# A change to a kernel

A Trainium2 kernel in Tile for eight cores. Each change is traced through the code before it is run; then its result is given, and at the end why.

## The inputs

From the reference program:

~~~python
kernel_name = 'mk_seq_preln_d1_jaxref_r4_86093f'
~~~

The reference program's inputs, by name, type and shape, before any split over the cores:

~~~text
L0_attn_hidden_states: bfloat16 [2, 2048, 256]
L0_attn_Wq: bfloat16 [256, 256]
L0_attn_bq: bfloat16 [256]
L0_attn_Wk: bfloat16 [256, 256]
L0_attn_bk: bfloat16 [256]
L0_attn_Wv: bfloat16 [256, 256]
L0_attn_bv: bfloat16 [256]
L0_attn_Ws: bfloat16 [256, 256]
L0_attn_bs: bfloat16 [256]
L0_ffn_Wg: bfloat16 [256, 8]
L0_ffn_bg: bfloat16 [8]
L0_ffn_W1: bfloat16 [8, 256, 1024]
L0_ffn_b1: bfloat16 [8, 1024]
L0_ffn_W2: bfloat16 [8, 1024, 256]
L0_ffn_b2: bfloat16 [8, 256]
~~~

## The kernel

This version passes the check below.

~~~python
import numpy as np
import concourse.bass as bass
from concourse import mybir
from concourse.masks import make_identity
from concourse.kernels.custom_comms.mesh import tile_mesh_allgather_device
BF = mybir.dt.bfloat16
F32 = mybir.dt.float32
I32 = mybir.dt.int32
AF = mybir.ActivationFunctionType
ALU = mybir.AluOpType
AX = mybir.AxisListType
ET = mybir.EngineType
EPS = 1e-5
NE = 8
def input_shard_spec():
    return {"L0_attn_hidden_states": (None, ("core_a", "core_b", "hbm"), None)}
def kernel(tc, ins, outs):
    nc = tc.nc
    x = ins["L0_attn_hidden_states"]
    out = outs[0]
    V, S, T, G, SY = nc.vector, nc.scalar, nc.tensor, nc.gpsimd, nc.sync
    from contextlib import ExitStack
    es = ExitStack()
    const = es.enter_context(tc.sbuf_pool(name="const", bufs=1))
    work = es.enter_context(tc.sbuf_pool(name="work", bufs=2))
    ppool = es.enter_context(tc.sbuf_pool(name="probs", bufs=4))
    psC = es.enter_context(tc.psum_pool(name="psC", bufs=1))
    psM = es.enter_context(tc.psum_pool(name="psM", bufs=2))
    psS = es.enter_context(tc.psum_pool(name="psS", bufs=2))
    def misc(shape, dt=F32):
        return psM.tile(shape, dt, tag="m", name="m")
    def score_tile(shape=(128, 2, 512), dt=F32):
        return psS.tile(list(shape), dt, tag="sc", name="sc")
    es.enter_context(tc.manual_schedule(engines={ET.PE, ET.Activation, ET.SP}))
    def after(inst, other, cls=mybir.DependencyClass.NoSync):
        tc.add_manual_dep(
            inst.ins, other.ins.name,
            mybir.DependencyInfo(cls, mybir.DependencyReason.DATA),
            reason="keeps the first exchange ahead")
    wraw = {}
    xt = [const.tile([128, 2, 256], BF, name=f"xt{b}") for b in range(2)]
    def load_x(b):
        SY.dma_start(out=xt[b][:], in_=x[b].rearrange("(p j) d -> p j d", j=2))
    def load_w(n, eng):
        t = const.tile([128, 2, 256], BF, name="raw" + n)
        eng.dma_start(out=t[:], in_=ins["L0_attn_" + n].rearrange("(a p) e -> p a e", p=128))
        wraw[n] = t
    load_x(0)
    load_w("Wk", S)
    ident = const.tile([128, 128], BF, name="ident")
    identf = const.tile([128, 128], F32, name="identf")
    make_identity(nc, ident[:])
    KA = [[const.tile([128, 8, 256], BF, name=f"KA{b}{r}") for r in range(2)] for b in range(2)]
    VA = [[const.tile([128, 8, 2, 8, 18], BF, name=f"VA{b}{r}") for r in range(2)] for b in range(2)]
    flat = lambda t: t[:].rearrange("p r f -> p r f") if len(t.shape) == 3 else t[:].rearrange("p r j h d -> p r (j h d)")
    cm = tc.collective(replica_groups=[list(range(8))], shared_outs=[flat(t) for b in range(2) for t in KA[b] + VA[b]], sems=8)
    cc = cm.__enter__()
    vraw = const.tile([8, 128], BF, name="vraw")
    V.memset(vraw[:], 0.0)
    for i, n in enumerate(("L0_attn_bk", "L0_attn_bq", "L0_attn_bs")):
        G.dma_start(out=vraw[2 * i : 2 * i + 2, :], in_=ins[n].rearrange("(a p) -> a p", p=128))
    load_w("Wv", SY)
    load_w("Wq", S)
    load_w("Ws", SY)
    load_x(1)
    hm = np.zeros((128, 12), np.float32)
    for p in range(128):
        hm[p, (p // 16) % 4] = 1.0
    hm[:, 4:12] = np.arange(8)
    hmask = const.tile([128, 12], F32, name="hmask")
    SY.dma_start(out=hmask[:], in_=nc.inline_tensor(hm, name="hm")[:])
    vl = [const.tile([128, 2, 2, 8, 18], BF, name=f"vl{b}") for b in range(2)]
    kl = [const.tile([128, 2, 256], BF, name=f"kl{b}") for b in range(2)]
    for b in range(2):
        V.memset(vl[b][:, :, :, :, 16:18], 1.0)
    w1 = [const.tile([128, 2, 1024], BF, name=f"w1_{e}") for e in range(NE)]
    w2 = [const.tile([128, 8, 256], BF, name=f"w2_{e}") for e in range(NE)]
    vecs = const.tile([128, 128], BF, name="vecs")
    bv_bc = const.tile([128, 256], BF, name="bv_bc")
    bg_bc = const.tile([128, NE], BF, name="bg_bc")
    wg_bf = const.tile([128, 2, NE], BF, name="wg_bf")
    b2 = const.tile([NE, 256], BF, name="b2")
    xr = const.tile([128, 4, 256], F32, name="xr")
    wg = const.tile([128, 2, NE], F32, name="wg")
    def late_loads():
        SY.dma_start(out=vecs[0:64, :], in_=ins["L0_ffn_b1"].rearrange("e (c p) -> (e c) p", p=128))
        SY.dma_start(out=bv_bc[:], in_=ins["L0_attn_bv"][:].partition_broadcast(128))
        SY.dma_start(out=bg_bc[:], in_=ins["L0_ffn_bg"][:].partition_broadcast(128))
        SY.dma_start(out=wg_bf[:], in_=ins["L0_ffn_Wg"].rearrange("(a p) e -> p a e", p=128))
        SY.dma_start(out=b2[:], in_=ins["L0_ffn_b2"][:, :])
        for c in range(4):
            G.tensor_tensor(xr[:, c, :], xt[c // 2][:, c % 2, :], bv_bc[:], ALU.add)
        G.tensor_copy(wg[:], wg_bf[:])
    def weight_loads(behind):
        for e in range(NE):
            i = SY.dma_start(out=w1[e][:], in_=ins["L0_ffn_W1"][e].rearrange("(a p) f -> p a f", p=128))
            if e == 0:
                after(i, behind, mybir.DependencyClass.Sync)
        for e in range(NE):
            SY.dma_start(out=w2[e][:], in_=ins["L0_ffn_W2"][e].rearrange("(c p) d -> p c d", p=128))
    warm = const.tile([128, 1], F32, name="warm")
    epst = const.tile([128, 1], F32, name="epst")
    V.memset(warm[:], 1.0)
    V.memset(epst[:], EPS)
    S.activation(warm[:], warm[:], AF.Sqrt)
    def rstd_of(mv, n, tag):
        ve = work.tile([128, n], F32, tag=tag + "ve", name="ve")
        V.tensor_scalar(ve[:], mv[:, :, 1], EPS, None, ALU.add)
        sh = work.tile([128, n], I32, tag=tag + "sh", name="sh")
        V.tensor_scalar(sh[:], ve[:].bitcast(I32), 1, None, ALU.logical_shift_right)
        yi = work.tile([128, n], I32, tag=tag + "yi", name="yi")
        V.tensor_scalar(yi[:], sh[:], -1.0, float(0x5F3759DF), ALU.mult, ALU.add)
        y = yi[:].bitcast(F32)
        for it in range(2):
            t = work.tile([128, n], F32, tag=tag + "t", name="t")
            V.tensor_tensor(t[:], ve[:], y, ALU.mult)
            V.scalar_tensor_tensor(t[:], t[:], -0.5, y, ALU.mult, ALU.mult)
            y2 = work.tile([128, n], F32, tag=tag + f"y{it}", name="y2")
            V.scalar_tensor_tensor(y2[:], t[:], 1.5, y, ALU.add, ALU.mult)
            y = y2[:]
        return y
    xnT = [const.tile([128, 2, 256], BF, name=f"xnT{b}") for b in range(2)]
    def ln(b):
        st = work.tile([128, 2, 6], F32, tag="st", name="st")
        mv = work.tile([128, 2, 2], F32, tag="mv", name="mv")
        for j in range(2):
            V.bn_stats(st[:, j, :], xt[b][:, j, :])
        for j in range(2):
            V.bn_aggr(mv[:, j, :], st[:, j, :])
        sd = work.tile([128, 2], F32, tag="sd", name="sd")
        S.activation(sd[:], mv[:, :, 1], AF.Sqrt, bias=epst[:])
        rs = work.tile([128, 2], F32, tag="rs", name="rs")
        V.reciprocal(rs[:], sd[:])
        xn = work.tile([128, 2, 256], BF, tag="xn", name="xn")
        for j in range(2):
            V.tensor_scalar(xn[:, j, :], xt[b][:, j, :], mv[:, j, 0:1], rs[:, j : j + 1], ALU.subtract, ALU.mult)
        return xn
    def prep_tr(b, xn):
        ps = misc([128, 2, 256], BF)
        for j in range(2):
            for eb in range(2):
                T.transpose(ps[:, eb, j * 128 : (j + 1) * 128], xn[:, j, eb * 128 : (eb + 1) * 128], ident[:])
        V.tensor_copy(xnT[b][:], ps[:])
    def prep_k(b):
        ps = misc([128, 2, 256])
        for rt in range(2):
            for eb in range(2):
                T.matmul(ps[:, rt, :], wT["Wk"][:, eb, rt * 128 : (rt + 1) * 128], xnT[b][:, eb, :], start=eb == 0, stop=eb == 1)
        S.activation(kl[b][:, 0, :], ps[:, 0, :], AF.Identity, bias=bk[:, 0:1])
        V.tensor_scalar(kl[b][:, 1, :], ps[:, 1, :], bk[:, 1:2], None, ALU.add)
    def prep_v(b):
        ps = misc([128, 2, 256])
        for j in range(2):
            for eb in range(2):
                T.matmul(ps[:, j, :], xnT[b][:, eb, j * 128 : (j + 1) * 128], wT["Wv"][:, eb, :], start=eb == 0, stop=eb == 1)
        for rt in range(2):
            V.tensor_copy(vl[b][:, rt, :, :, 0:16], ps[:, :, rt * 128 : (rt + 1) * 128].rearrange("p j (h d) -> p j h d", d=16))
    def exchange(i, dst, src):
        inc = cc.remote_dma_broadcast_einops(flat(dst), src, remote_sem=cc.sems[i], repeat="R p f -> S p R f")
        cc.wait_inc(cc.sems[i], inc, acquire=[flat(dst)])
    def send_k(b, r):
        exchange(4 * b + r, KA[b][r], kl[b][:, r, :])
    def send_v(b, r):
        exchange(4 * b + 2 + r, VA[b][r], vl[b][:, r].rearrange("p j h d -> p (j h d)"))
    qx, qps, qth = {}, {}, {}
    def prep_q_mm(c):
        ps = misc([128, 4, 128])
        for k, n in enumerate(("Wq", "Ws")):
            for rt in range(2):
                for eb in range(2):
                    T.matmul(ps[:, 2 * k + rt, :], wT[n][:, eb, rt * 128 : (rt + 1) * 128], xnT[c // 2][:, eb, (c % 2) * 128 : (c % 2 + 1) * 128], start=eb == 0, stop=eb == 1)
        qps[c] = ps
    def prep_q_act(c):
        ps = qps[c]
        th = work.tile([128, 2, 128], F32, tag="th", name="th", bufs=1)
        for rt in range(2):
            S.activation(th[:, rt, :], ps[:, 2 + rt, :], AF.Tanh, bias=hbs[:, rt : rt + 1], scale=0.5)
        q1 = work.tile([128, 2, 128], BF, tag="q1", name="q1")
        qm = work.tile([128, 2, 4, 128], BF, tag="qm", name="qm", bufs=1)
        t = work.tile([128, 2, 4, 128], BF, tag="qx", name="qx", bufs=4)
        s1 = work.tile([128, 2, 128], BF, tag="s1", name="s1")
        for rt in range(2):
            V.tensor_scalar(q1[:, rt, :], ps[:, rt, :], bq[:, rt : rt + 1], None, ALU.add)
        for j in range(4):
            V.tensor_scalar(qm[:, :, j, :], q1[:], hmask[:, j : j + 1], None, ALU.mult)
        for rt in range(2):
            V.tensor_scalar(s1[:, rt, :], th[:, rt, :], 0.05, 1.0, ALU.mult, ALU.add)
            last = V.tensor_tensor(t[:, rt], qm[:, rt], s1[:, rt : rt + 1, :].to_broadcast([128, 4, 128]), ALU.mult)
        qx[c] = t
        return last
    slots = [(c, g, j, rt) for c in range(4) for rt in range(2) for g in range(8) for j in range(2)]
    sc_tiles, p_tiles, accs = {}, {}, {}
    def emit_scores(k):
        c, g, j, rt = slots[k]
        ps = score_tile()
        for rg in range(2):
            sl = slice(64 * rg, 64 * rg + 64)
            T.matmul(ps[:, rg, :], KA[c // 2][rt][sl, g, j * 128 : (j + 1) * 128], qx[c][sl, rt, :, :], start=True, stop=True)
        sc_tiles[k] = ps
    def emit_exp(k):
        p = ppool.tile([128, 2, 512], BF, tag="p", name="p")
        S.activation(p[:], sc_tiles.pop(k)[:], AF.Exp, scale=0.25)
        p_tiles[k] = p
    def emit_ctx(k):
        c, g, j, rt = slots[k]
        if k % 32 == 0:
            accs[c] = [psC.tile([128, 16, 17], F32, tag=f"acc{h}", name=f"acc{h}") for h in range(2)]
        p = p_tiles.pop(k)
        for rg in range(2):
            for jj in range(4):
                h = rt * 8 + rg * 4 + jj
                for hf in range(2):
                    sl = slice(64 * hf, 64 * hf + 64)
                    last = T.matmul(
                        accs[c][hf][:, h, :],
                        p[sl, rg, jj * 128 : (jj + 1) * 128],
                        VA[c // 2][rt][sl, g, j, h - 8 * rt, 0:17],
                        start=(k % 32 == 0 and rg == 0 and jj == 0),
                        stop=(k % 32 == 31 and rg == 1 and jj == 3),
                        skip_group_check=True,
                    )
        return last
    x2, x2n, xm, xf, wt, acc, hpre, lg = {}, {}, {}, {}, {}, {}, {}, {}
    def post_norm(c):
        a0, a1 = accs.pop(c)
        cs = work.tile([128, 16, 17], F32, tag="cs", name="cs", bufs=1)
        V.tensor_copy(cs[:], a0[:])
        V.tensor_tensor(cs[:], cs[:], a1[:], ALU.add)
        rc = work.tile([128, 16], F32, tag="rc", name="rc")
        V.reciprocal(rc[:], cs[:, :, 16])
        t = work.tile([128, 16, 16], F32, tag="x2", name="x2")
        V.tensor_tensor(t[:], cs[:, :, 0:16], rc[:].unsqueeze(2).to_broadcast([128, 16, 16]), ALU.mult)
        tf = t[:].rearrange("p h d -> p (h d)")
        V.tensor_tensor(tf, tf, xr[:, c, :], ALU.add)
        x2[c] = tf
        st = work.tile([128, 6], F32, tag="st2", name="st2")
        V.bn_stats(st[:], tf)
        mv = work.tile([128, 1, 2], F32, tag="mv2", name="mv2")
        V.bn_aggr(mv[:, 0, :], st[:])
        rs = rstd_of(mv[:], 1, "m")
        n = work.tile([128, 256], F32, tag="x2n", name="x2n", bufs=1)
        V.tensor_scalar(n[:], tf, mv[:, 0, 0:1], rs[:, 0:1], ALU.subtract, ALU.mult)
        x2n[c] = n
    def post_tr(c):
        ps = misc([128, 2, 128])
        for eb in range(2):
            T.transpose(ps[:, eb, :], x2n[c][:, eb * 128 : (eb + 1) * 128], identf[:])
        f = work.tile([128, 2, 128], F32, tag="xf", name="xf")
        V.tensor_copy(f[:], ps[:])
        b = work.tile([128, 2, 128], BF, tag="xm", name="xm")
        V.tensor_copy(b[:], f[:])
        xf[c], xm[c] = f, b
    def gate_mm(c):
        ps = misc([128, NE])
        for eb in range(2):
            T.matmul(ps[:], xf[c][:, eb, :], wg[:, eb, :], start=eb == 0, stop=eb == 1)
        l = work.tile([128, NE], F32, tag="l", name="l")
        V.tensor_tensor(l[:], ps[:], bg_bc[:], ALU.add)
        m8 = work.tile([128, 8], F32, tag="m8", name="m8")
        V.max(m8[:], l[:])
        nmd = work.tile([128, 1], F32, tag="nmd", name="nmd")
        V.tensor_scalar(nmd[:], m8[:, 0:1], m8[:, 1:2], -0.5, ALU.add, ALU.mult)
        ix = work.tile([128, 8], mybir.dt.uint32, tag="ix", name="ix")
        V.max_index(ix[:], m8[:], l[:])
        fx = work.tile([128, 2], F32, tag="fx", name="fx")
        V.tensor_copy(fx[:], ix[:, 0:2])
        mk = work.tile([128, NE], F32, tag="mk", name="mk")
        V.tensor_scalar(mk[:], hmask[:, 4:12], fx[:, 0:1], 0.5, ALU.is_equal, ALU.mult)
        mk2 = work.tile([128, NE], F32, tag="mk2", name="mk2")
        V.tensor_scalar(mk2[:], hmask[:, 4:12], fx[:, 1:2], 0.5, ALU.is_equal, ALU.mult)
        V.tensor_tensor(mk[:], mk[:], mk2[:], ALU.add)
        lg[c] = (l, nmd, mk)
    def gate_act(c):
        l, nmd, mk = lg[c]
        ex = work.tile([128, NE], F32, tag="ex", name="ex")
        S.activation(ex[:], l[:], AF.Tanh, bias=nmd[:])
        w = const.tile([128, NE], F32, name=f"w{c}")
        V.scalar_tensor_tensor(w[:], ex[:], 1.0, mk[:], ALU.add, ALU.mult)
        wt[c] = w
    def post_b2(c):
        ps = misc([NE, 128])
        T.transpose(ps[:], wt[c][:], identf[:])
        wb = work.tile([NE, 128], BF, tag="wb", name="wb")
        V.tensor_copy(wb[:], ps[:])
        lg[c] = wb
    def post_b2b(c):
        ps2 = misc([128, 256])
        T.matmul(ps2[:], lg[c][:], b2[:], start=True, stop=True)
        a = const.tile([128, 256], F32, name=f"accum{c}")
        V.tensor_tensor(a[:], ps2[:], x2[c], ALU.add)
        acc[c] = a
    def w1_half(c, e, hf, full=False):
        if e == 0 and (hf == 0):
            hpre[c] = work.tile([128, NE, 8, 128], BF, tag="hpre", name="hpre", bufs=2)
        n = 8 if full else 4
        ps = score_tile((128, 8, 128)) if full else misc([128, 4, 128])
        f0 = 0 if full else hf * 4
        for f in range(n):
            for eb in range(2):
                T.matmul(ps[:, f, :], w1[e][:, eb, (f0 + f) * 128 : (f0 + f + 1) * 128], xm[c][:, eb, :], start=eb == 0, stop=eb == 1)
        V.tensor_tensor(
            hpre[c][:, e, f0 : f0 + n, :], ps[:],
            b1T[:, e * 8 + f0 : e * 8 + f0 + n].unsqueeze(2).to_broadcast([128, n, 128]), ALU.add)
    def gelu(c, e, n=2):
        v = hpre[c][:, e : e + n, :, :]
        S.activation(v, v, AF.Gelu)
    obs = {}
    def w2_exp(c, e):
        ps = misc([128, 256])
        for f in range(8):
            T.matmul(ps[:], hpre[c][:, e, f, :], w2[e][:, f, :], start=f == 0, stop=f == 7)
        dst = acc[c]
        if e == NE - 1:
            dst = obs[c] = work.tile([128, 256], BF, tag="ob", name="ob")
        V.scalar_tensor_tensor(dst[:], ps[:], wt[c][:, e : e + 1], acc[c][:], ALU.mult, ALU.add)
    every = const.tile([128, 4, 8, 256], BF, name="every")
    outv = out.rearrange("b (r p j) d -> b j p r d", r=8, j=2)
    def send(c):
        tile_mesh_allgather_device(tc, every[:, c, :, :], obs[c][:], "R p f -> S p R f", replica_groups=[list(range(8))])
        SY.dma_start(out=outv[c // 2, c % 2], in_=every[:, c, :, :])
    wT = {}
    def weight_T(n, eng):
        ps = score_tile((128, 2, 256), BF)
        for rb in range(2):
            for eb in range(2):
                T.transpose(ps[:, eb, rb * 128 : (rb + 1) * 128], wraw[n][:, rb, eb * 128 : (eb + 1) * 128], ident[:])
        t = const.tile([128, 2, 256], BF, name=n + "T")
        (S.copy if eng is S else V.tensor_copy)(t[:], ps[:])
        wT[n] = t
    xn0 = ln(0)
    weight_T("Wk", S)
    ps = misc([128, 8], BF)
    T.transpose(ps[:], vraw[:], ident[0:8, 0:8])
    vT = const.tile([128, 8], F32, name="vT")
    S.copy(vT[:], ps[:])
    bk, bq = vT[:, 0:2], vT[:, 2:4]
    prep_tr(0, xn0)
    prep_k(0)
    send_k(0, 0)
    weight_T("Wv", S)
    prep_v(0)
    send_v(0, 0)
    send_k(0, 1)
    send_v(0, 1)
    hbs = const.tile([128, 2], F32, name="hbs")
    V.tensor_scalar(hbs[:], vT[:, 4:6], 0.5, None, ALU.mult)
    xn1 = ln(1)
    weight_T("Wq", S)
    weight_T("Ws", V)
    prep_q_mm(0)
    S.activation(warm[:], warm[:], AF.Exp)
    prep_q_act(0)
    prep_tr(1, xn1)
    prep_k(1)
    for r in range(2):
        send_k(1, r)
    prep_v(1)
    for r in range(2):
        send_v(1, r)
    cm.__exit__(None, None, None)
    late_loads()
    make_identity(nc, identf[:])
    emit_scores(0)
    emit_scores(1)
    b1T = const.tile([128, 64], F32, name="b1T")
    def load_b1():
        ps = misc([128, 64], BF)
        T.transpose(ps[:], vecs[0:64, :], ident[0:64, 0:64])
        V.tensor_copy(b1T[:], ps[:])
    bg = {}
    def at(k, f, *a):
        bg.setdefault(k, []).append((f, a))
    for c in range(1, 4):
        at(c * 4, prep_q_mm, c)
        at(c * 4 + 2, prep_q_act, c)
    at(26, load_b1)
    for c in range(3):
        k0 = (c + 1) * 32
        at(k0 + 1, post_norm, c)
        at(k0 + 8, post_tr, c)
        at(k0 + 9, gate_mm, c)
        at(k0 + 12, gate_act, c)
        at(k0 + 14, post_b2, c)
        at(k0 + 16, post_b2b, c)
        for i in range(16):
            at(k0 + 10 + 2 * i if c < 2 else k0 + 13 + i, w1_half, c, i // 2, i % 2)
    kb = 32 * 3 + 10
    late = []
    for c in range(2):
        for e in range(0, NE, 2):
            at(kb, gelu, c, e)
            for ee in (e, e + 1):
                if c == 1 and ee >= 4:
                    late.append((c, ee))
                else:
                    at(kb, w2_exp, c, ee)
    at(kb, send, 0)
    for i, (c, ee) in enumerate(late):
        at(kb + 1 + i, w2_exp, c, ee)
    at(kb + 1 + len(late), send, 1)
    LAG = 1
    for k in range(128):
        if 2 <= k + 1 < 128:
            emit_scores(k + 1)
        emit_exp(k)
        if k >= LAG:
            last = emit_ctx(k - LAG)
            if k == LAG + 1:
                weight_loads(last)
        for f, a in bg.get(k, []):
            f(*a)
    for k in range(128 - LAG, 128):
        emit_ctx(k)
    post_norm(3)
    for e in range(0, NE, 2):
        gelu(2, e)
        w2_exp(2, e)
        w2_exp(2, e + 1)
        if e == 2:
            post_tr(3)
    for e in range(NE + 2):
        if e < NE:
            w1_half(3, e, 0, full=True)
        if e == 0:
            gate_mm(3)
        if 1 <= e <= NE:
            gelu(3, e - 1, 1)
        if e == 1:
            gate_act(3)
            post_b2(3)
            send(2)
        if e == 2:
            post_b2b(3)
        if e >= 2:
            w2_exp(3, e - 2)
    send(3)
    es.close()
~~~

## The check

Each version is built for the chip and then run in the instruction-level simulator with its race detector on. The run must end, and the outputs must be finite and agree with the reference within bounds. A version can fail by a data race, a semaphore race, a deadlock, NaN or inf, wrong values, a read of memory that it has not written, or a refusal by the build. The simulator fills memory that was never written with NaN and refuses most reads of bytes that still belong to an earlier tile. Tile gives a tile its slot at its first write; tiles of one tag take their slots in the order in which the code first writes them, while other ready work may be reordered; a deadlock over slots is found when the kernel is built. The race detector takes semaphore waits and drains, with what follows from them, as order. Queue order serves between TensorE's matmuls and transposes, except in the row-tile case below; on another engine it does not order a compute instruction's write after an earlier compute instruction's read, whatever the distance. It also counts as data races, when nothing orders them, two engines on one PSUM bank and 32-partition quadrant, reads included; two matmuls from different row tiles of one tiling mode into one bank and quadrant; and two Pool instructions in which different Q7 cores both read or both write the same 16 partitions, the cores being counted from each operand's start partition. A wait on an engine's compute instruction covers its earlier compute instructions. Most reads of SBUF or PSUM bytes last written under another tensor's name are refused, padding included.

## Change 1, to the kernel above

~~~diff
--- before.py
+++ after.py
@@ -11,6 +11,7 @@
 AX = mybir.AxisListType
 ET = mybir.EngineType
 EPS = 1e-5
+LIMIT = 60.0
 NE = 8
 def input_shard_spec():
     return {"L0_attn_hidden_states": (None, ("core_a", "core_b", "hbm"), None)}
@@ -52,8 +53,9 @@
     make_identity(nc, ident[:])
     KA = [[const.tile([128, 8, 256], BF, name=f"KA{b}{r}") for r in range(2)] for b in range(2)]
     VA = [[const.tile([128, 8, 2, 8, 18], BF, name=f"VA{b}{r}") for r in range(2)] for b in range(2)]
+    NK = const.tile([128, 8, 2], F32, name="NK")
     flat = lambda t: t[:].rearrange("p r f -> p r f") if len(t.shape) == 3 else t[:].rearrange("p r j h d -> p r (j h d)")
-    cm = tc.collective(replica_groups=[list(range(8))], shared_outs=[flat(t) for b in range(2) for t in KA[b] + VA[b]], sems=8)
+    cm = tc.collective(replica_groups=[list(range(8))], shared_outs=[flat(t) for b in range(2) for t in KA[b] + VA[b]] + [NK[:]], sems=9)
     cc = cm.__enter__()
     vraw = const.tile([8, 128], BF, name="vraw")
     V.memset(vraw[:], 0.0)
@@ -63,16 +65,20 @@
     load_w("Wq", S)
     load_w("Ws", SY)
     load_x(1)
-    hm = np.zeros((128, 12), np.float32)
+    hm = np.zeros((128, 20), np.float32)
     for p in range(128):
         hm[p, (p // 16) % 4] = 1.0
     hm[:, 4:12] = np.arange(8)
-    hmask = const.tile([128, 12], F32, name="hmask")
+    for p in range(128):
+        hm[p, 12 + p // 16] = 1.0
+    hmask = const.tile([128, 20], F32, name="hmask")
     SY.dma_start(out=hmask[:], in_=nc.inline_tensor(hm, name="hm")[:])
     vl = [const.tile([128, 2, 2, 8, 18], BF, name=f"vl{b}") for b in range(2)]
     kl = [const.tile([128, 2, 256], BF, name=f"kl{b}") for b in range(2)]
     for b in range(2):
         V.memset(vl[b][:, :, :, :, 16:18], 1.0)
+    hb = const.tile([128, 8], BF, name="hb")
+    V.tensor_copy(hb[:], hmask[:, 12:20])
     w1 = [const.tile([128, 2, 1024], BF, name=f"w1_{e}") for e in range(NE)]
     w2 = [const.tile([128, 8, 256], BF, name=f"w2_{e}") for e in range(NE)]
     vecs = const.tile([128, 128], BF, name="vecs")
@@ -187,7 +193,75 @@
             V.tensor_scalar(s1[:, rt, :], th[:, rt, :], 0.05, 1.0, ALU.mult, ALU.add)
             last = V.tensor_tensor(t[:, rt], qm[:, rt], s1[:, rt : rt + 1, :].to_broadcast([128, 4, 128]), ALU.mult)
         qx[c] = t
-        return last
+        qs = work.tile([128, 2, 128], BF, tag="qs", name="qs", bufs=1)
+        V.tensor_tensor(qs[:], q1[:], s1[:], ALU.mult)
+        V.tensor_tensor(qsq[:, :, c * 128 : (c + 1) * 128], qs[:], qs[:], ALU.mult)
+    ksq = [const.tile([128, 2, 256], BF, name=f"ksq{b}") for b in range(2)]
+    qsq = const.tile([128, 2, 512], BF, name="qsq")
+    slow = const.tile([128, 4, 256], BF, name="slow")
+    use = const.tile([128, 256], mybir.dt.uint16, name="use")
+    V.memset(use[:], 0)
+    G.memset(slow[:], 0.0)
+    nk = const.tile([128, 2], F32, name="nk")
+    def guard_norms():
+        for b in range(2):
+            G.tensor_tensor(ksq[b][:], kl[b][:], kl[b][:], ALU.mult)
+        ps = misc([128, 2, 8, 8])
+        for rt in range(2):
+            for j in range(4):
+                T.matmul(ps[:, 0, 4 * rt + j, :], ksq[j // 2][:, rt, (j % 2) * 128 : (j % 2 + 1) * 128], hb[:], start=True, stop=True)
+                T.matmul(ps[:, 1, 4 * rt + j, :], qsq[:, rt, j * 128 : (j + 1) * 128], hb[:], start=True, stop=True)
+        V.tensor_reduce(nk[:], ps[:].rearrange("p k a h -> p k (a h)"), AX.X, ALU.max)
+        inc = cc.remote_dma_broadcast_einops(NK[:], nk[:], remote_sem=cc.sems[8], repeat="R p f -> S p R f")
+        cc.wait_inc(cc.sems[8], inc, acquire=[NK[:]])
+        cm.__exit__(None, None, None)
+    flag = const.tile([1, 1], I32, name="flag")
+    def guard_flag():
+        g2 = work.tile([128, 2], F32, tag="g2", name="g2")
+        V.tensor_reduce(g2[:], NK[:].rearrange("p r k -> p k r"), AX.X, ALU.max)
+        ps = misc([1, 2, 128])
+        for k in range(2):
+            T.transpose(ps[:, k, :], g2[:, k : k + 1], identf[:])
+        m = work.tile([1, 2], F32, tag="gm", name="gm")
+        V.tensor_reduce(m[:], ps[:], AX.X, ALU.max)
+        V.tensor_scalar(flag[:], m[:, 0:1], m[:, 1:2], (4.0 * LIMIT) ** 2, ALU.mult, ALU.is_le)
+    def slow_rows(c, h):
+        rt, rg, jj = h // 8, (h % 8) // 4, h % 4
+        sl = slice(64 * rg, 64 * rg + 64)
+        K, VV = KA[c // 2][rt], VA[c // 2][rt]
+        scr = work.tile([128, 2, 16, 128], BF, tag="hpre", name="scr", bufs=2)
+        p, pT = scr[:, 0].rearrange("p a f -> p (a f)"), scr[:, 1]
+        mx = work.tile([128, 4], F32, tag="mx", name="mx")
+        def scores(i):
+            ps = misc([128, 512])
+            T.matmul(ps[:], qx[c][sl, rt, jj, :], K[sl, 2 * i : 2 * i + 2, :], start=True, stop=True)
+            return ps
+        for i in range(4):
+            V.tensor_reduce(mx[:, i : i + 1], scores(i)[:], AX.X, ALU.max)
+        m1 = work.tile([128, 1], F32, tag="m1", name="m1")
+        V.tensor_reduce(m1[:], mx[:], AX.X, ALU.max)
+        nm = work.tile([128, 1], F32, tag="nm", name="nm")
+        V.tensor_scalar(nm[:], m1[:], -0.25, None, ALU.mult)
+        for i in range(4):
+            S.activation(p[:, i * 512 : (i + 1) * 512], scores(i)[:], AF.Exp, bias=nm[:], scale=0.25)
+        for a in range(2):
+            pt = misc([128, 8, 128], BF)
+            for i in range(8):
+                T.transpose(pt[:, i, :], p[:, (8 * a + i) * 128 : (8 * a + i + 1) * 128], ident[:])
+            V.tensor_copy(pT[:, 8 * a : 8 * a + 8, :], pt[:])
+        ac = misc([128, 17])
+        for i in range(16):
+            T.matmul(ac[:], pT[:, i, :], VV[:, i // 2, i % 2, h % 8, 0:17], start=i == 0, stop=i == 15)
+        rc = work.tile([128, 1], F32, tag="src", name="src")
+        V.reciprocal(rc[:], ac[:, 16:17])
+        V.tensor_scalar(slow[:, c, h * 16 : (h + 1) * 16], ac[:, 0:16], rc[:], None, ALU.mult)
+    def guard():
+        fast = nc.values_load(flag[0:1, 0:1], min_val=0, max_val=1)
+        with tc.If(fast == 0, preferred_fallthrough_block=False):
+            V.memset(use[:], 1)
+            for c in range(4):
+                for h in range(16):
+                    slow_rows(c, h)
     slots = [(c, g, j, rt) for c in range(4) for rt in range(2) for g in range(8) for j in range(2)]
     sc_tiles, p_tiles, accs = {}, {}, {}
     def emit_scores(k):
@@ -231,6 +305,7 @@
         t = work.tile([128, 16, 16], F32, tag="x2", name="x2")
         V.tensor_tensor(t[:], cs[:, :, 0:16], rc[:].unsqueeze(2).to_broadcast([128, 16, 16]), ALU.mult)
         tf = t[:].rearrange("p h d -> p (h d)")
+        V.copy_predicated(tf, use[:], slow[:, c, :])
         V.tensor_tensor(tf, tf, xr[:, c, :], ALU.add)
         x2[c] = tf
         st = work.tile([128, 6], F32, tag="st2", name="st2")
@@ -313,11 +388,11 @@
         if e == NE - 1:
             dst = obs[c] = work.tile([128, 256], BF, tag="ob", name="ob")
         V.scalar_tensor_tensor(dst[:], ps[:], wt[c][:, e : e + 1], acc[c][:], ALU.mult, ALU.add)
-    every = const.tile([128, 4, 8, 256], BF, name="every")
+    every = const.tile([128, 2, 8, 256], BF, name="every")
     outv = out.rearrange("b (r p j) d -> b j p r d", r=8, j=2)
     def send(c):
-        tile_mesh_allgather_device(tc, every[:, c, :, :], obs[c][:], "R p f -> S p R f", replica_groups=[list(range(8))])
-        SY.dma_start(out=outv[c // 2, c % 2], in_=every[:, c, :, :])
+        tile_mesh_allgather_device(tc, every[:, c % 2, :, :], obs[c][:], "R p f -> S p R f", replica_groups=[list(range(8))])
+        SY.dma_start(out=outv[c // 2, c % 2], in_=every[:, c % 2, :, :])
     wT = {}
     def weight_T(n, eng):
         ps = score_tile((128, 2, 256), BF)
@@ -357,7 +432,6 @@
     prep_v(1)
     for r in range(2):
         send_v(1, r)
-    cm.__exit__(None, None, None)
     late_loads()
     make_identity(nc, identf[:])
     emit_scores(0)
@@ -374,6 +448,9 @@
         at(c * 4, prep_q_mm, c)
         at(c * 4 + 2, prep_q_act, c)
     at(26, load_b1)
+    at(16, guard_norms)
+    at(20, guard_flag)
+    at(31, guard)
     for c in range(3):
         k0 = (c + 1) * 32
         at(k0 + 1, post_norm, c)
~~~

### Trace

1. The hunks, in order.
 - `LIMIT = 60.0` is added.
 - `NK` [128,8,2] F32 joins `shared_outs`, and `sems` goes from 8 to 9.
 - `hmask` grows from 12 to 20 columns, and `hb` [128,8] BF is copied from columns 12:20.
 - `prep_q_act` drops its return and writes `qs` (tag `qs`, bufs=1) and a slice of `qsq`.
 - New const tiles are `ksq0/1`, `qsq`, `slow`, `use`, `nk` and `flag`.
 - `guard_norms`, `guard_flag`, `slow_rows` and `guard` are new. They use tag `m` in PSUM, tag `hpre` and small work tags.
 - `post_norm` gains `V.copy_predicated(tf, use[:], slow[:, c, :])`.
 - `every` halves to two slots, indexed `c % 2`.
 - `cm.__exit__` moves from before `late_loads` into `guard_norms`.
 - The three guard stages are placed at k=16, 20 and 31.

2. SBUF space. A rough sum of the old kernel is about 144.6 KB const, 59.4 KB work and 8.2 KB probs, near 212,200 bytes. The Trainium skill (SBUF page) leaves about 208 KiB = 212,992 usable, so the growth must be counted. `every` goes from 4·8·256·2 = 16384 to 8192, which frees 8192. The additions are:
 - `ksq` 2·1024 = 2048, `qsq` 2·512·2 = 2048, `slow` 4·256·2 = 2048;
 - `use` 512 and `qs` 512;
 - `NK` 64, the `hmask` growth 32, `hb` 32, `nk` 32, `flag` 32;
 - `g2`, `gm`, `mx`, `m1`, `nm`, `src` at two slots of 32, 384.

 The total is 7744, below 8192. `scr` is 2·16·128·2 = 8192 bytes in tag `hpre`, whose slots are already 16384. The footprint falls by about 448 bytes.

3. Mask data. `hm[p, 12 + p // 16]` reaches column 19 at p=127, inside 20. Columns 0:4 and 4:12 are unchanged, so `hmask[:, 4:12]` in `gate_mm` still reads the indices. `hb` waits for the `hmask` DMA through the tile dependency. Column h of `hb` selects the 16 partitions of one head.

4. Is everything in `guard_norms` written first? `prep_q_act` runs for c=0 before the loop and for c=1,2,3 at k=6, 10, 14. Slices 0:128, 128:256, 256:384 and 384:512 of `qsq` therefore exist by k=16. `kl[b]` is written in both halves by `prep_k`. `ksq` is computed on Pool from SBUF only, over all 128 partitions, so each Q7 core keeps to its own.

5. PSUM in `guard_norms`. `misc([128, 2, 8, 8])` is 128 fp32 = 512 bytes, one bank. For rt=0, j=0 the output is `ps[:, 0, 0, :]`; for rt=1, j=3 it is `ps[:, 1, 7, :]`. All 16 outputs are disjoint, eight columns each. Every matmul has `start=True`. Does a later start spoil earlier results? The Trainium skill (PSUM page) says that `first_mm` clears the bits over the bank and leaves the data, and nothing accumulates here. All contract over 128 rows, so no two row tiles share the bank. One VectorE reduction reads it after the last.

6. The exchange. `nk` [128,2] goes to `NK[:]` [128,8,2] with the same `"R p f -> S p R f"`. The older calls use `cc.sems[4 * b + r]` and `cc.sems[4 * b + 2 + r]`, which are 0..7; the new one uses `cc.sems[8]`, the ninth of 9. No semaphore is shared, and `wait_inc` names `acquire=[NK[:]]` ahead of the read in `guard_flag`.

7. The later exit. `emit_scores(0)` now reads `KA` while the context is open. Could it read before arrival? Each exchange is followed by `cc.wait_inc(cc.sems[i], inc, acquire=[flat(dst)])`, which ties the destination to the wait itself. The next collective is `send(0)` at k=106, after the exit at k=16, so no contexts nest. All cores run the same sequence, and none of the instructions ahead of the norm send depends on `NK`. No cycle appears. What the exit itself emits is not printed.

8. `guard_flag`. `g2` is [128,2]. Transposing a [128,1] column gives [1,128], and both fit in [1,2,128] F32, 1024 bytes. `identf` is made before the loop, hence before k=20. The reduction gives [1,2]. The flag is (max k²·max q²) ≤ (240)², since 0.25·|q||k| ≤ 60 means |q||k| ≤ 240. Both product and comparison are fp32, the product with a per-partition scalar operand; the 0/1 result goes to an I32 tile.

9. `guard`, branch not taken. `use` keeps zeros from its memset and `slow` keeps zeros from Pool, so both are initialised. `post_norm(0)` at k=33 comes after the branch at 31, and the tile dependencies hold it behind the possible writes. `tf` keeps the fast result. The operands of `copy_predicated` are fp32 [128,256], uint16 [128,256] and bf16 [128,256], all SBUF at partition 0, so the quadrant rule of VectorE is met. The Trainium skill does not say whether mask width must equal data width; the mask is an integer type with one element per value.

10. `guard`, branch taken. For c=0, h=0 the query is `qx[0][0:64, 0, 0, :]` and the keys are `K[0:64, 2*i:2*i+2, :]`, giving N=512 fp32, exactly one bank. For h=7: rt=0, rg=1, jj=3, rows 64:128. For c=3, h=15: rt=1, rg=1, jj=3, batch 1. Four `qx` slots with bufs=4 keep every c alive. Do rows 0:64 (h=3) and rows 64:128 (h=4) meet in a bank? Each score tile holds one matmul and is read by VectorE or ScalarE before its slot is reused, so a wait lies between.

11. Continuing the slow path: key block 2g+j is transposed to `pT[:, 2g+j]` and meets `VV[:, i // 2, i % 2, h % 8, 0:17]` with i=2g+j, so the order agrees. The last, i=15, reads g=7, j=1. `pt` is 8·128·2 = 2048 bytes in BF, matching its input dtype as a transpose needs. Column 16 is the ones column, so the reciprocal is of the sum. The maximum subtraction keeps exp finite.

12. Slots around the branch. At k=31 the `m` tiles of `load_b1` (k=26) and of the guards are already read. Live tiles include score 32 and probability 31, in other pools. Tag `hpre` is first used by `scr`, and by `w1_half` only from k=42, after the branch. Each `scr` ends its life inside the block, so two slots suffice and no later tile is needed to free one.

13. Reuse of `every`. `send(2)` has peers write slot 0, which the output DMA of `send(0)` reads. Could a peer write early? `send(0)` is emitted at k=106 and `send(2)` in the tail, after `gelu(3, 0, 1)`. The local read is a tracked access of `every[:, 0]`, and the gather is handed that same view as destination. The helper's ready handshake is not printed; whether it carries the write-after-read to peers rests there. It is the only place where an old value could be overwritten by another core. No printed line breaks the order.

14. Weighing. Space shrinks, semaphore indices fit, every new tile has a writer before its reader, and both branch outcomes compute the same attention. The riskiest new access is the remote write into `every[:, c % 2]` for c=2 and 3, closed as far as printed by the tracked DMA read of the same view; the mixed widths in `copy_predicated` and the branch under a manual schedule come next. The forecast is a pass, with that residual doubt.

Verdict before the run: it passes the check (chance of passing: 70 in 100).

### Result

The version passed the check.

## Why change 1 passed

A near version deadlocked:

~~~text
concourse.bass_interp.DeadlockException: Deadlock detected!
Tile sc_1173 (needed by I-1170, BassTileConditionalBlock from kernel.py::261) is waiting for a slot of tag 'sc' (without tag= or offset=, a tile's tag is its name) of pool 'psS' (bufs=2); only 1 of that tag's slots is held (by sc_1135), but this control-flow block can't start until as many are free as its body uses.
If the tiles on a line above must be live at the same time, raise bufs= for their tag or give some of them another tag.
Core 0, ins I-4821, InstMatmult from kernel.py::273 deadlocked waiting for instruction I-4769, InstMatmult from kernel.py::236 to start in instruction I-4821
[cut]
~~~

From that version to this one (the hunks that bear on the fault; one other is left out):

~~~diff
--- before.py
+++ after.py
@@ -229,29 +230,27 @@
         sl = slice(64 * rg, 64 * rg + 64)
         K, VV = KA[c // 2][rt], VA[c // 2][rt]
-        sc = []
-        mx = work.tile([128, 2], F32, tag="mx", name="mx")
+        scr = work.tile([128, 2, 16, 128], BF, tag="hpre", name="scr", bufs=2)
+        p, pT = scr[:, 0].rearrange("p a f -> p (a f)"), scr[:, 1]
+        mx = work.tile([128, 4], F32, tag="mx", name="mx")
+        def scores(i):
+            ps = misc([128, 512])
+            T.matmul(ps[:], qx[c][sl, rt, jj, :], K[sl, 2 * i : 2 * i + 2, :], start=True, stop=True)
+            return ps
+        for i in range(4):
+            V.tensor_reduce(mx[:, i : i + 1], scores(i)[:], AX.X, ALU.max)
+        m1 = work.tile([128, 1], F32, tag="m1", name="m1")
+        V.tensor_reduce(m1[:], mx[:], AX.X, ALU.max)
+        nm = work.tile([128, 1], F32, tag="nm", name="nm")
+        V.tensor_scalar(nm[:], m1[:], -0.25, None, ALU.mult)
+        for i in range(4):
+            S.activation(p[:, i * 512 : (i + 1) * 512], scores(i)[:], AF.Exp, bias=nm[:], scale=0.25)
         for a in range(2):
-            ps = score_tile()
-            for i in range(2):
-                T.matmul(ps[:, i, :], qx[c][sl, rt, jj, :], K[sl, 4 * a + 2 * i : 4 * a + 2 * i + 2, :], start=True, stop=True)
-            V.tensor_reduce(mx[:, a : a + 1], ps[:].rearrange("p a f -> p (a f)"), AX.X, ALU.max)
-            sc.append(ps)
-        nm = work.tile([128, 1], F32, tag="nm", name="nm")
-        V.tensor_scalar(nm[:], mx[:, 0:1], mx[:, 1:2], -0.25, ALU.max, ALU.mult)
-        pT = []
-        for a in range(2):
-            p = ppool.tile([128, 2, 512], BF, tag="p", name="p")
-            S.activation(p[:], sc[a][:], AF.Exp, bias=nm[:], scale=0.25)
             pt = misc([128, 8, 128], BF)
-            pf = p[:].rearrange("p a f -> p (a f)")
             for i in range(8):
-                T.transpose(pt[:, i, :], pf[:, i * 128 : (i + 1) * 128], ident[:])
-            q = ppool.tile([128, 8, 128], BF, tag="p", name="p")
-            V.tensor_copy(q[:], pt[:])
-            pT.append(q)
+                T.transpose(pt[:, i, :], p[:, (8 * a + i) * 128 : (8 * a + i + 1) * 128], ident[:])
+            V.tensor_copy(pT[:, 8 * a : 8 * a + 8, :], pt[:])
         ac = misc([128, 17])
-        for a in range(2):
-            for i in range(8):
-                T.matmul(ac[:], pT[a][:, i, :], VV[:, 4 * a + i // 2, i % 2, h % 8, 0:17], start=a == 0 and i == 0, stop=a == 1 and i == 7)
+        for i in range(16):
+            T.matmul(ac[:], pT[:, i, :], VV[:, i // 2, i % 2, h % 8, 0:17], start=i == 0, stop=i == 15)
         rc = work.tile([128, 1], F32, tag="src", name="src")
         V.reciprocal(rc[:], ac[:, 16:17])
~~~

The change could most easily have broken at the branch emitted at k=31. The loop there runs `emit_scores(k + 1)` for slot 32, `emit_exp(31)`, `emit_ctx(30)`, then `guard`. Score tile 32 stays held across the block, because its reader `emit_exp(32)` follows on ScalarE, an engine named in `manual_schedule`.

The rule comes from the message: a control-flow block "can't start until as many are free as its body uses". The near version's `slow_rows` took `ps = score_tile()` for both halves, so the body used both `sc` slots of `psS` (bufs=2). Only one was free; `sc_1135`, likely score tile 32, held the other, and it could be released only after the block.

The passing body takes no `sc` slot: `def scores(i)` uses `misc([128, 512])`. Every earlier `m` tile, the last from `load_b1` at k=26, is read before k=31, so both `psM` slots can come free. Probabilities moved from `ppool` to tag `hpre`, first used outside by `w1_half` at k=42. That also avoids `p` tile 31, live until `emit_ctx(31)`; the old body took `p` tiles from four slots, but the message names only `sc`.

On a chip. No chip run of this version is shown, and a pass in the simulator leaves that open.

The trace in hindsight. The forecast was right. Step 12 decided it: it names score 32 and probability 31 as live in other pools and finds `m` and `hpre` free. It lacks the block rule, and step 14 ranks other accesses as riskier. Step 2 is false at "59.4 KB work": recounting the printed work tags with 32-byte padding gives 58,368 bytes, so the old total is about 211,100 rather than "near 212,200"; the net fall of 448 bytes stands. The result settles the build doubts: mask widths in step 9, and the branch under a manual schedule. Step 13 rested on the unprinted gather helper; the detector reported no race there. Whether the simulated inputs took the branch is not printed, so the slow path's values are not shown as run.

To carry over. When adding a conditional block to a Tile loop under a manual schedule, list each tag its body allocates and each tile of that tag still live at that point whose release follows the block. The body needs its slots free before it can start.
